# A change to a kernel

A Trainium2 kernel in Tile for eight cores. Each change is traced through the code before it is run; then its result is given, and at the end why.

## The inputs

From the reference program:

~~~python
kernel_name = 'mk_adj_resnorm_d2_adj_r2_33b544'
_drawn_inputs = setup_float32
def setup_float32(seed: int=0):
    np.random.seed(seed)
    _w = jnp.asarray
    def _rec_inputs():
        import jax
        import jax.numpy as jnp
        _gk = jax.random.key(0)
        x = -0.000929 + 1 * jax.random.normal(jax.random.fold_in(_gk, 1), (8192, 128), jnp.float32)
        _a = jax.random.bernoulli(jax.random.fold_in(_gk, 2), 0.000244141, (8192, 8192))
        _a = jnp.logical_or(_a, jnp.swapaxes(_a, -1, -2))
        _a = jnp.logical_or(_a, jnp.eye(8192, dtype=bool))
        _af = _a.astype(jnp.float32)
        _af = _af * jax.random.uniform(jax.random.fold_in(_gk, 3), (8192, 8192), jnp.float32, 0.05, 1)
        adj = _af
        return (x, adj)
    x, adj = _rec_inputs()
    def _L0_gnn_setup():
        import jax, jax.numpy as jnp
        import numpy as np
        N = 4096
        IN_DIM = 128
        OUT_DIM = 128
        key = jax.random.key(0)
        k1, k2, k3, k4 = jax.random.split(key, 4)
        X = jax.random.normal(k1, (N, IN_DIM), dtype=jnp.float32)
        A = jax.random.uniform(k2, (N, N), dtype=jnp.float32)
        limit = float(np.sqrt(6.0 / (IN_DIM + OUT_DIM)))
        W = jax.random.uniform(k3, (OUT_DIM, IN_DIM), dtype=jnp.float32, minval=-limit, maxval=limit)
        b = jnp.zeros((OUT_DIM,), dtype=jnp.float32)
        return {'X': X, 'A': A, 'W': W, 'b': b}
    _L0_gnn_all = _L0_gnn_setup()
    _L0_gnn_in = {k: v for k, v in _L0_gnn_all.items() if k in ('W', 'b')}
    del _L0_gnn_all
    def _L1_gnn_setup():
        import jax, jax.numpy as jnp
        import numpy as np
        N = 8192
        F_IN = 128
        F_OUT = 128
        K = 3
        key = jax.random.key(0)
        k1, k2, k3 = jax.random.split(key, 3)
        x = jax.random.normal(k1, (N, F_IN), dtype=jnp.float32)
        L_tilde = jax.random.normal(k2, (N, N), dtype=jnp.float32) / jnp.sqrt(jnp.float32(N))
        weight = jax.random.normal(k3, (K, F_IN, F_OUT), dtype=jnp.float32) * (1.0 / np.sqrt(F_IN))
        bias = jnp.zeros((F_OUT,), dtype=jnp.float32)
        return {'x': x, 'L_tilde': L_tilde, 'weight': weight, 'bias': bias}
    _L1_gnn_all = _L1_gnn_setup()
    _L1_gnn_in = {k: v for k, v in _L1_gnn_all.items() if k in ('weight', 'bias')}
    del _L1_gnn_all
    return {'x': x, 'adj': adj, 'L0_gnn_W': _L0_gnn_in['W'], 'L0_gnn_b': _L0_gnn_in['b'], 'L1_gnn_weight': _L1_gnn_in['weight'], 'L1_gnn_bias': _L1_gnn_in['bias']}
def setup_float32(seed=0):
    import zlib
    import numpy as np
    out = dict(_drawn_inputs(seed))
    spreads = {'L0_gnn_b': (0.0, 0.1), 'L1_gnn_bias': (0.0, 0.335)}
    factors = {}
    for name, (base, spread) in spreads.items():
        noise = np.random.default_rng([zlib.crc32(name.encode()), seed]).standard_normal(out[name].shape)
        drawn = base * np.exp(spread * noise) if base else spread * noise
        out[name] = jnp.asarray(drawn.astype(out[name].dtype))
    for name, factor in factors.items():
        out[name] = (out[name] * factor).astype(out[name].dtype)
    return out
def setup_inputs():
    return {k: jnp.asarray(v).astype(jnp.bfloat16) for k, v in setup_float32(0).items()}
~~~

## The kernel

This version passes the check below.

~~~python
import numpy as np
import concourse.bass as bass
import concourse.tile as tile
from concourse import mybir
BF = mybir.dt.bfloat16
F32 = mybir.dt.float32
AL = mybir.AluOpType
ACTF = mybir.ActivationFunctionType
ENG = mybir.EngineType
ALLC = [list(range(8))]
C8 = ("core_a", "core_b", "hbm")
def input_shard_spec():
    return {"x": (C8, None), "adj": (C8, None)}
def _consts():
    p = np.arange(128)
    sel = (p[:, None] % 32 == np.arange(32)[None, :]).astype(np.float32)
    idn = np.eye(128, dtype=np.float32)
    return np.concatenate([sel, idn], axis=1)
def kernel(tc, ins, outs):
    nc = tc.nc
    x, adj = ins["x"], ins["adj"]
    out = outs[0]
    PSUM = bass.MemoryType.PSUM
    adjv = adj[:, :].rearrange("(t g i e) (q k) -> t e g q i k", t=4, g=4, i=32, e=2, q=4, k=2048)
    xv = x[:, :].rearrange("(t p e) f -> p t (e f)", t=4, p=128, e=2)
    outv = out[:, :].rearrange("(c t p e) f -> t p c (e f)", c=8, t=4, p=128, e=2)
    ctab = nc.inline_tensor(_consts(), name="ctab")
    with (
        tc.sbuf_pool(name="keep", bufs=1) as keep,
        tc.sbuf_pool(name="sm", bufs=4) as sm,
        tc.sbuf_pool(name="big", bufs=2) as big,
        tc.tile_pool(name="acc", bufs=5, space=PSUM) as accp,
        tc.tile_pool(name="aux", bufs=3, space=PSUM) as auxp,
        tc.manual_schedule(engines={ENG.PE}),
    ):
        AT = [keep.tile([128, 32, 128], F32, name=f"at{m}") for m in range(8)]
        ATb = [a[:].bitcast(BF).rearrange("p b (i e) -> p b i e", e=2) for a in AT]
        base = keep.tile([128, 8, 128], F32, name="base")
        P1 = keep.tile([128, 8, 128], F32, name="P1")
        xo = keep.tile([128, 8, 128], BF, name="xo")
        cst = keep.tile([128, 160], F32, name="cst")
        idb = keep.tile([128, 128], BF, name="idb")
        wl0 = keep.tile([128, 128], BF, name="wl0")
        wT0 = keep.tile([128, 128], BF, name="wT0")
        wk = keep.tile([128, 3, 128], BF, name="wk")
        wcat = keep.tile([128, 4, 128], BF, name="wcat")
        b0 = keep.tile([128, 128], BF, name="b0")
        b1 = keep.tile([128, 128], BF, name="b1")
        dinv = keep.tile([128, 8], F32, name="dinv")
        one = keep.tile([128, 1], F32, name="one")
        mhalf = keep.tile([128, 1], F32, name="mhalf")
        eps = keep.tile([128, 1], F32, name="eps")
        sel, idf = cst[:, 0:32], cst[:, 32:160]
        def mms(acc, row, ks, src, first, last):
            t, e = row // 2, row % 2
            n = len(ks)
            for i, (a, m) in enumerate(ks):
                nc.tensor.matmul(
                    acc[t][:, e, :],
                    lhsT=ATb[row][:, 8 * (m // 2) + a, :, m % 2],
                    rhs=src(a, m),
                    start=(first and i == 0 and e == 0),
                    stop=(last and i == n - 1),
                    skip_group_check=True,
                )
        def stats(pre):
            st = sm.tile([128, 6], F32, name="st")
            mv = sm.tile([128, 2], F32, name="mv")
            rs = sm.tile([128, 2], F32, name="rs")
            nc.vector.bn_stats(out=st[:], in_=pre)
            nc.vector.bn_aggr(out=mv[:], in_=st[:])
            nc.scalar.activation(rs[:, 0:1], mv[:, 1:2], ACTF.Sqrt, bias=eps[:])
            nc.vector.reciprocal(out=rs[:, 1:2], in_=rs[:, 0:1])
            return mv, rs
        acc = [accp.tile([128, 2, 128], F32, tag="acc", name="acc") for t in range(4)]
        x1Ts = {}
        def boundary_a(m):
            x1b = big.tile([128, 128], BF, tag="x1b", name="x1b")
            pre = big.tile([128, 128], F32, tag="wpre", name="pre")
            nc.vector.scalar_tensor_tensor(
                out=pre[:], in0=acc[m // 2][:, m % 2, :], scalar=dinv[:, m : m + 1], in1=base[:, m, :],
                op0=AL.mult, op1=AL.add,
            )
            mv, rs = stats(pre[:])
            nc.vector.tensor_scalar(
                out=x1b[:], in0=pre[:], scalar1=mv[:, 0:1], scalar2=rs[:, 1:2], op0=AL.subtract, op1=AL.mult
            )
            px = auxp.tile([128, 128], BF, tag="aux", name="px1")
            nc.tensor.transpose(px[:], x1b[:], idb[:])
            x1Ts[m] = big.tile([128, 128], BF, tag="x1T", name="x1T")
            nc.vector.tensor_copy(out=x1Ts[m][:], in_=px[:])
        def boundary_b(m):
            pp = auxp.tile([128, 3, 128], F32, tag="aux", name="pp")
            nc.tensor.matmul(pp[:], lhsT=x1Ts[m][:], rhs=wcat[:, 0:3, :], start=True, stop=False, skip_group_check=True)
            nc.tensor.matmul(pp[:, 2, :], lhsT=x1Ts[m][:], rhs=wcat[:, 3, :], start=False, stop=True, skip_group_check=True)
            nc.scalar.copy(xo[:, m, :], pp[:, 0, :])
            nc.scalar.copy(P1[:, m, :], pp[:, 1, :])
            nc.vector.tensor_tensor(out=base[:, m, :], in0=pp[:, 2, :], in1=b1[:], op=AL.add)
        with tc.sbuf_pool(name="ph1", bufs=1) as ph1:
            nat = [ph1.tile([128, 2048], BF, name=f"nat{i}") for i in range(8)]
            Y = [ph1.tile([128, 8, 128], BF, name=f"Y{m}") for m in range(8)]
            junk = P1[:].rearrange("p a f -> p (a f)").bitcast(BF)
            ym = [ph1.tile([128, 128], BF, name=f"ym{m}") for m in range(8)]
            z = ph1.tile([128, 8, 128], F32, name="z")
            nc.scalar.dma_start(out=cst[:], in_=ctab[:, :])
            nc.scalar.dma_start(out=xo[:].rearrange("p (t e) f -> p t (e f)", e=2), in_=xv)
            nc.gpsimd.dma_start(out=wl0[:], in_=ins["L0_gnn_W"][:, :])
            nc.gpsimd.dma_start(out=wk[:], in_=ins["L1_gnn_weight"][:, :, :].rearrange("k f o -> f k o"))
            nc.gpsimd.dma_start(out=b0[:], in_=ins["L0_gnn_b"][:].rearrange("(o f) -> o f", o=1).to_broadcast([128, 128]))
            nc.gpsimd.dma_start(out=b1[:], in_=ins["L1_gnn_bias"][:].rearrange("(o f) -> o f", o=1).to_broadcast([128, 128]))
            nc.vector.memset(one[:], 1.0)
            nc.vector.memset(mhalf[:], -0.5)
            nc.vector.memset(eps[:], 1e-5)
            warm = sm.tile([128, 1], F32, name="warm")
            nc.scalar.activation(warm[:], one[:], ACTF.Sqrt)
            nc.vector.tensor_copy(out=idb[:], in_=idf)
            pw = auxp.tile([128, 128], BF, tag="aux", name="pw")
            nc.tensor.transpose(pw[:], wl0[:], idb[:])
            nc.vector.tensor_copy(out=wT0[:], in_=pw[:])
            for h in range(2):
                px = auxp.tile([128, 4, 128], BF, tag="aux", name="px")
                for j in range(4):
                    nc.tensor.transpose(px[:, j, :], xo[:, 4 * h + j, :], idb[:])
                xT = big.tile([128, 4, 128], BF, tag="w1k", name="xT")
                nc.vector.tensor_copy(out=xT[:], in_=px[:])
                pz = auxp.tile([128, 4, 128], F32, tag="aux", name="pz")
                for j in range(4):
                    nc.tensor.matmul(pz[:, j, :], lhsT=xT[:, j, :], rhs=wT0[:], start=True, stop=True)
                nc.vector.tensor_copy(out=z[:, 4 * h : 4 * h + 4, :], in_=pz[:])
            wd = big.tile([128, 128], F32, tag="wpre", name="wd")
            for d, s in ((0, 2), (1, 1)):
                nc.gpsimd.tensor_copy(out=wcat[:, d, :], in_=wk[:, s, :])
            nc.gpsimd.tensor_tensor(out=wd[:], in0=wk[:, 0, :], in1=wk[:, 2, :], op=AL.subtract)
            nc.gpsimd.tensor_tensor(out=wd[:], in0=wd[:], in1=idf, op=AL.add)
            nc.gpsimd.tensor_copy(out=wcat[:, 2, :], in_=wd[:])
            nc.gpsimd.tensor_tensor(out=wcat[:, 3, :], in0=wd[:], in1=wcat[:, 2, :], op=AL.subtract)
            for m in range(8):
                nc.gpsimd.tensor_tensor(out=base[:, m, :], in0=xo[:, m, :], in1=b0[:], op=AL.add)
            ysrc = lambda a, m: Y[m][:, a, :]
            started = set()
            def blk(r, k):
                mms(acc, r, [(a, k) for a in range(8)], ysrc, first=(r // 2 not in started), last=(k == 7))
                started.add(r // 2)
            def own(m):
                nc.tensor.matmul(
                    acc[m // 2][:, m % 2, :], lhsT=idb[:], rhs=ym[m][:], start=(m // 2 not in started), stop=False,
                    skip_group_check=True,
                )
                started.add(m // 2)
            def load_and_degree(m):
                t, e = m // 2, m % 2
                D = sm.tile([128, 4], F32, name="D")
                for g in range(4):
                    nt = nat[(4 * m + g) % 8]
                    ld = nc.sync.dma_start(out=nt[:], in_=adjv[t, e, g])
                    loads.append(ld.ins)
                    if len(loads) > AHEAD:
                        tc.add_manual_dep(
                            ld.ins, loads[-1 - AHEAD].name,
                            mybir.DependencyInfo(mybir.DependencyClass.Sync, mybir.DependencyReason.DATA),
                            reason="few loads in flight, so that a broadcast does not queue behind many",
                        )
                    def turn():
                        nc.vector.transpose(
                            out=AT[m][:, :, 32 * g : 32 * g + 32].rearrange("p b (h i) -> p b h i", h=2),
                            in_=nt[:].bitcast(F32).rearrange("p (h b i) -> p b h i", h=2, i=16),
                        )
                    if g == 3:
                        nc.vector.tensor_scalar(
                            out=nt[:], in0=nt[:], scalar1=1.0, scalar2=0.0,
                            op0=AL.mult, op1=AL.add, accum_out=D[:, g : g + 1],
                        )
                    else:
                        nc.scalar.activation(junk, nt[:], ACTF.Copy, accum_out=D[:, g : g + 1])
                    turn()
                pd = auxp.tile([128, 1], F32, tag="aux", name="pd")
                for g in range(4):
                    nc.tensor.matmul(
                        pd[32 * g : 32 * g + 32, :], lhsT=sel, rhs=D[:, g : g + 1], start=True, stop=True,
                        skip_group_check=True,
                    )
                return pd
            def make_y(m, pd):
                dg = sm.tile([128, 4], F32, name="dg")
                di = dinv[:, m : m + 1]
                if m < 7:
                    nc.vector.tensor_scalar(out=dg[:, 0:1], in0=pd[:], scalar1=1.0, scalar2=None, op0=AL.add)
                    nc.gpsimd.tensor_scalar(
                        out=dg[:, 1:2], in0=dg[:, 0:1], scalar1=0.0, scalar2=None, op0=AL.is_equal
                    )
                    nc.gpsimd.tensor_tensor(out=dg[:, 2:3], in0=dg[:, 0:1], in1=dg[:, 1:2], op=AL.add)
                    nc.gpsimd.tensor_tensor(out=dg[:, 3:4], in0=dg[:, 2:3], in1=mhalf[:], op=AL.pow)
                    nc.gpsimd.tensor_tensor(out=di, in0=dg[:, 3:4], in1=dg[:, 1:2], op=AL.subtract)
                    eng = nc.gpsimd
                else:
                    nc.vector.tensor_scalar(
                        out=dg[:, 0:1], in0=pd[:], scalar1=1.0, scalar2=0.0, op0=AL.add, op1=AL.is_equal
                    )
                    nc.vector.scalar_tensor_tensor(
                        out=dg[:, 1:2], in0=pd[:], scalar=1.0, in1=dg[:, 0:1], op0=AL.add, op1=AL.add
                    )
                    nc.vector.reciprocal(out=dg[:, 2:3], in_=dg[:, 1:2])
                    nc.scalar.activation(dg[:, 3:4], dg[:, 2:3], ACTF.Sqrt)
                    nc.vector.tensor_tensor(out=di, in0=dg[:, 3:4], in1=dg[:, 0:1], op=AL.subtract)
                    eng = nc.vector
                eng.tensor_scalar(
                    out=ym[m][:], in0=z[:, m, :], scalar1=di, scalar2=0.0, op0=AL.mult, op1=AL.add
                )
            AHEAD = 3
            loads = []
            hold = {5: 1, 6: 2}
            todo = []
            with tc.collective(replica_groups=ALLC, shared_outs=[y[:] for y in Y], sems=8) as cc:
                for m in range(8):
                    pd = load_and_degree(m)
                    with tc.high_priority():
                        make_y(m, pd)
                        cc.remote_dma_broadcast_einops(
                            Y[m][:], ym[m][:], remote_sem=cc.sems[m], repeat="R (a p) f -> S (R p) a f", sizes={"p": 16}
                        )
                    cc.wait_inc(cc.sems[m], 16, acquire=[Y[m][:]])
                    if m < 7:
                        todo += [(m, k) for k in range(m - 1)]
                        if m:
                            todo += [(r, m - 1) for r in range(m + 1)]
                        todo.append((m, None))
                        n = len(todo) - hold.get(m, 0)
                        for r, k in todo[:n]:
                            own(r) if k is None else blk(r, k)
                        todo = todo[n:]
                for r, k in todo + [(r, 6) for r in range(7)] + [(7, k) for k in range(2)]:
                    own(r) if k is None else blk(r, k)
                own(7)
                for r in range(4):
                    blk(r, 7)
                boundary_a(0)
                blk(4, 7)
                boundary_a(1)
                boundary_b(0)
                blk(5, 7)
                boundary_a(2)
                boundary_b(1)
                blk(6, 7)
                boundary_a(3)
                boundary_b(2)
                for k in range(2, 8):
                    blk(7, k)
                    if k % 2:
                        boundary_b(2 + k // 2)
                        boundary_a(3 + k // 2)
        with tc.sbuf_pool(name="ph2", bufs=1, reuse_waits="tile") as ph2:
            G = [ph2.tile([128, 8, 128], BF, name=f"G{t}") for t in range(8)]
            Q = [ph2.tile([128, 8, 256], BF, name=f"Q{t}") for t in range(4)]
            O = [ph2.tile([128, 8, 256], BF, name=f"O{t}") for t in range(4)]
            gsrc = lambda a, m: G[m][:, a, :]
            qsrc = lambda a, m: Q[m // 2][:, a, (m % 2) * 128 : (m % 2) * 128 + 128]
            acc2 = [accp.tile([128, 2, 128], F32, tag="acc", name="acc") for t in range(4)]
            al8 = lambda k: [(a, k) for a in range(8)]
            with tc.collective(replica_groups=ALLC, shared_outs=[g[:] for g in G], sems=8) as cc:
                def send(m):
                    cc.remote_dma_broadcast_einops(
                        G[m][:], xo[:, m, :], remote_sem=cc.sems[m], repeat="R (a p) f -> S (R p) a f", sizes={"p": 16}
                    )
                    cc.wait_inc(cc.sems[m], 16, acquire=[G[m][:]])
                for m in range(6):
                    send(m)
                for r in range(8):
                    mms(acc2, r, al8(0), gsrc, first=True, last=False)
                    if r == 0:
                        boundary_b(6)
                        send(6)
                    if r == 1:
                        boundary_a(7)
                    if r == 2:
                        boundary_b(7)
                        send(7)
                for k in range(1, 4):
                    for r in range(8):
                        mms(acc2, r, al8(k), gsrc, first=False, last=False)
            with tc.collective(replica_groups=ALLC, shared_outs=[g[:] for g in Q + O], sems=9) as cc:
                for t in range(4):
                    for r in (2 * t, 2 * t + 1):
                        for k in range(4, 8):
                            mms(acc2, r, al8(k), gsrc, first=False, last=(k == 7))
                    qm = big.tile([128, 2, 128], BF, tag="snd", name="qm")
                    nc.vector.scalar_tensor_tensor(
                        out=qm[:], in0=acc2[t][:], scalar=2.0, in1=P1[:, 2 * t : 2 * t + 2, :],
                        op0=AL.mult, op1=AL.add,
                    )
                    cc.remote_dma_broadcast_einops(
                        Q[t][:], qm[:].rearrange("p e f -> p (e f)"), remote_sem=cc.sems[t],
                        repeat="R (a p) f -> S (R p) a f", sizes={"p": 16},
                    )
                    cc.wait_inc(cc.sems[t], 16, acquire=[Q[t][:]])
                acc3 = [accp.tile([128, 2, 128], F32, tag="acc", name="acc") for t in range(4)]
                for k in range(4):
                    for r in range(8):
                        mms(acc3, r, al8(k), qsrc, first=(k == 0), last=False)
                def finish(rows, sem):
                    t = rows[0] // 2
                    om = big.tile([128, 2, 128], BF, tag="snd", name="om")
                    e0, e1 = rows[0] % 2, rows[-1] % 2 + 1
                    for r in rows:
                        pre = big.tile([128, 128], F32, tag="wpre", name="pre")
                        nc.vector.tensor_tensor(out=pre[:], in0=acc3[t][:, r % 2, :], in1=base[:, r, :], op=AL.add)
                        mv, rs = stats(pre[:])
                        nc.vector.tensor_scalar(
                            out=om[:, r % 2, :], in0=pre[:], scalar1=mv[:, 0:1], scalar2=rs[:, 1:2],
                            op0=AL.subtract, op1=AL.mult,
                        )
                    cc.remote_dma_broadcast_einops(
                        O[t][:, :, 128 * e0 : 128 * e1], om[:, e0:e1, :].rearrange("p e f -> p (e f)"),
                        remote_sem=sem, repeat="R p f -> S p R f",
                    )
                    cc.wait_inc(sem, 16, acquire=[O[t][:, :, 128 * e0 : 128 * e1]])
                for t in range(4):
                    for r in (2 * t, 2 * t + 1):
                        for k in range(4, 8):
                            mms(acc3, r, al8(k), qsrc, first=False, last=(k == 7))
                        if t == 3:
                            finish([r], cc.sems[4 + r - 3 if r == 7 else 7])
                    if t < 3:
                        finish([2 * t, 2 * t + 1], cc.sems[4 + t])
                    nc.sync.dma_start(out=outv[t], in_=O[t][:])
~~~

## The check

Each version is built for the chip and then run in the instruction-level simulator with its race detector on. The run must end, and the outputs must be finite and agree with the reference within bounds. A version can fail by a data race, a semaphore race, a deadlock, NaN or inf, wrong values, a read of memory that it has not written, or a refusal by the build. The simulator fills memory that was never written with NaN and refuses most reads of bytes that still belong to an earlier tile. Tile gives a tile its slot at its first write; tiles of one tag take their slots in the order in which the code first writes them, while other ready work may be reordered; a deadlock over slots is found when the kernel is built. The race detector takes semaphore waits and drains, with what follows from them, as order. Queue order serves between TensorE's matmuls and transposes, except in the row-tile case below; on another engine it does not order a compute instruction's write after an earlier compute instruction's read, whatever the distance. It also counts as data races, when nothing orders them, two engines on one PSUM bank and 32-partition quadrant, reads included; two matmuls from different row tiles of one tiling mode into one bank and quadrant; and two Pool instructions in which different Q7 cores both read or both write the same 16 partitions, the cores being counted from each operand's start partition. A wait on an engine's compute instruction covers its earlier compute instructions. Most reads of SBUF or PSUM bytes last written under another tensor's name are refused, padding included.

## Change 1, to the kernel above

~~~diff
--- before.py
+++ after.py
@@ -31,7 +31,7 @@
         tc.sbuf_pool(name="big", bufs=2) as big,
         tc.tile_pool(name="acc", bufs=5, space=PSUM) as accp,
         tc.tile_pool(name="aux", bufs=3, space=PSUM) as auxp,
-        tc.manual_schedule(engines={ENG.PE}),
+        tc.manual_schedule(engines={ENG.PE, ENG.DVE, ENG.Activation}),
     ):
         AT = [keep.tile([128, 32, 128], F32, name=f"at{m}") for m in range(8)]
         ATb = [a[:].bitcast(BF).rearrange("p b (i e) -> p b i e", e=2) for a in AT]
@@ -74,22 +74,31 @@
             return mv, rs
         acc = [accp.tile([128, 2, 128], F32, tag="acc", name="acc") for t in range(4)]
         x1Ts = {}
-        def boundary_a(m):
-            x1b = big.tile([128, 128], BF, tag="x1b", name="x1b")
-            pre = big.tile([128, 128], F32, tag="wpre", name="pre")
+        def b_norm(m):
+            pre = base[:, m, :]
             nc.vector.scalar_tensor_tensor(
-                out=pre[:], in0=acc[m // 2][:, m % 2, :], scalar=dinv[:, m : m + 1], in1=base[:, m, :],
+                out=pre, in0=acc[m // 2][:, m % 2, :], scalar=dinv[:, m : m + 1], in1=base[:, m, :],
                 op0=AL.mult, op1=AL.add,
             )
-            mv, rs = stats(pre[:])
+            st = sm.tile([128, 6], F32, name="st")
+            mv = sm.tile([128, 2], F32, name="mv")
+            rs = sm.tile([128, 2], F32, name="rs")
+            nc.vector.bn_stats(out=st[:], in_=pre)
+            nc.vector.bn_aggr(out=mv[:], in_=st[:])
+            nc.scalar.activation(rs[:, 0:1], mv[:, 1:2], ACTF.Sqrt, bias=eps[:])
+            x1Ts[m] = (pre, mv, rs)
+        def b_turn(m):
+            pre, mv, rs = x1Ts[m]
+            nc.vector.reciprocal(out=rs[:, 1:2], in_=rs[:, 0:1])
+            x1b = big.tile([128, 128], BF, tag="x1b", name="x1b")
             nc.vector.tensor_scalar(
-                out=x1b[:], in0=pre[:], scalar1=mv[:, 0:1], scalar2=rs[:, 1:2], op0=AL.subtract, op1=AL.mult
+                out=x1b[:], in0=pre, scalar1=mv[:, 0:1], scalar2=rs[:, 1:2], op0=AL.subtract, op1=AL.mult
             )
             px = auxp.tile([128, 128], BF, tag="aux", name="px1")
             nc.tensor.transpose(px[:], x1b[:], idb[:])
             x1Ts[m] = big.tile([128, 128], BF, tag="x1T", name="x1T")
-            nc.vector.tensor_copy(out=x1Ts[m][:], in_=px[:])
-        def boundary_b(m):
+            nc.scalar.copy(x1Ts[m][:], px[:])
+        def b_mix(m):
             pp = auxp.tile([128, 3, 128], F32, tag="aux", name="pp")
             nc.tensor.matmul(pp[:], lhsT=x1Ts[m][:], rhs=wcat[:, 0:3, :], start=True, stop=False, skip_group_check=True)
             nc.tensor.matmul(pp[:, 2, :], lhsT=x1Ts[m][:], rhs=wcat[:, 3, :], start=False, stop=True, skip_group_check=True)
@@ -172,19 +181,20 @@
                         )
                     else:
                         nc.scalar.activation(junk, nt[:], ACTF.Copy, accum_out=D[:, g : g + 1])
-                    turn()
+                    if 4 * m + g < 31:
+                        turn()
                 pd = auxp.tile([128, 1], F32, tag="aux", name="pd")
                 for g in range(4):
                     nc.tensor.matmul(
                         pd[32 * g : 32 * g + 32, :], lhsT=sel, rhs=D[:, g : g + 1], start=True, stop=True,
                         skip_group_check=True,
                     )
-                return pd
+                return pd, turn
             def make_y(m, pd):
                 dg = sm.tile([128, 4], F32, name="dg")
                 di = dinv[:, m : m + 1]
                 if m < 7:
-                    nc.vector.tensor_scalar(out=dg[:, 0:1], in0=pd[:], scalar1=1.0, scalar2=None, op0=AL.add)
+                    nc.scalar.activation(dg[:, 0:1], pd[:], ACTF.Identity, bias=one[:])
                     nc.gpsimd.tensor_scalar(
                         out=dg[:, 1:2], in0=dg[:, 0:1], scalar1=0.0, scalar2=None, op0=AL.is_equal
                     )
@@ -212,13 +222,15 @@
             todo = []
             with tc.collective(replica_groups=ALLC, shared_outs=[y[:] for y in Y], sems=8) as cc:
                 for m in range(8):
-                    pd = load_and_degree(m)
+                    pd, turn = load_and_degree(m)
                     with tc.high_priority():
                         make_y(m, pd)
                         cc.remote_dma_broadcast_einops(
                             Y[m][:], ym[m][:], remote_sem=cc.sems[m], repeat="R (a p) f -> S (R p) a f", sizes={"p": 16}
                         )
                     cc.wait_inc(cc.sems[m], 16, acquire=[Y[m][:]])
+                    if m == 7:
+                        turn()
                     if m < 7:
                         todo += [(m, k) for k in range(m - 1)]
                         if m:
@@ -228,26 +240,23 @@
                         for r, k in todo[:n]:
                             own(r) if k is None else blk(r, k)
                         todo = todo[n:]
-                for r, k in todo + [(r, 6) for r in range(7)] + [(7, k) for k in range(2)]:
+                for r, k in todo + [(r, 6) for r in range(7)]:
                     own(r) if k is None else blk(r, k)
+                rest = [(7, k) for k in range(8)]
+                for i in range(9):
+                    if i < 7:
+                        blk(i, 7)
+                        b_norm(i)
+                    if i >= 2:
+                        blk(*rest.pop(0))
+                    if i >= 3:
+                        b_mix(i - 3)
+                    if i >= 2:
+                        b_turn(i - 2)
                 own(7)
-                for r in range(4):
-                    blk(r, 7)
-                boundary_a(0)
-                blk(4, 7)
-                boundary_a(1)
-                boundary_b(0)
-                blk(5, 7)
-                boundary_a(2)
-                boundary_b(1)
-                blk(6, 7)
-                boundary_a(3)
-                boundary_b(2)
-                for k in range(2, 8):
-                    blk(7, k)
-                    if k % 2:
-                        boundary_b(2 + k // 2)
-                        boundary_a(3 + k // 2)
+                blk(*rest.pop(0))
+                b_norm(7)
+                b_mix(6)
         with tc.sbuf_pool(name="ph2", bufs=1, reuse_waits="tile") as ph2:
             G = [ph2.tile([128, 8, 128], BF, name=f"G{t}") for t in range(8)]
             Q = [ph2.tile([128, 8, 256], BF, name=f"Q{t}") for t in range(4)]
@@ -262,17 +271,14 @@
                         G[m][:], xo[:, m, :], remote_sem=cc.sems[m], repeat="R (a p) f -> S (R p) a f", sizes={"p": 16}
                     )
                     cc.wait_inc(cc.sems[m], 16, acquire=[G[m][:]])
-                for m in range(6):
+                for m in range(7):
                     send(m)
                 for r in range(8):
-                    mms(acc2, r, al8(0), gsrc, first=True, last=False)
-                    if r == 0:
-                        boundary_b(6)
-                        send(6)
+                    mms(acc2, r, al8(0), gsrc, first=(r % 2 == 0), last=False)
                     if r == 1:
-                        boundary_a(7)
-                    if r == 2:
-                        boundary_b(7)
+                        b_turn(7)
+                    if r == 3:
+                        b_mix(7)
                         send(7)
                 for k in range(1, 4):
                     for r in range(8):
@@ -301,11 +307,11 @@
                     om = big.tile([128, 2, 128], BF, tag="snd", name="om")
                     e0, e1 = rows[0] % 2, rows[-1] % 2 + 1
                     for r in rows:
-                        pre = big.tile([128, 128], F32, tag="wpre", name="pre")
-                        nc.vector.tensor_tensor(out=pre[:], in0=acc3[t][:, r % 2, :], in1=base[:, r, :], op=AL.add)
-                        mv, rs = stats(pre[:])
+                        pre = base[:, r, :]
+                        nc.vector.tensor_tensor(out=pre, in0=acc3[t][:, r % 2, :], in1=base[:, r, :], op=AL.add)
+                        mv, rs = stats(pre)
                         nc.vector.tensor_scalar(
-                            out=om[:, r % 2, :], in0=pre[:], scalar1=mv[:, 0:1], scalar2=rs[:, 1:2],
+                            out=om[:, r % 2, :], in0=pre, scalar1=mv[:, 0:1], scalar2=rs[:, 1:2],
                             op0=AL.subtract, op1=AL.mult,
                         )
                     cc.remote_dma_broadcast_einops(
~~~

### Trace

1. The hunks, in order.
 - `tc.manual_schedule` now holds DVE and Activation as well as PE.
 - `boundary_a` splits into `b_norm` (in place on `base[:, m, :]`, tags `st`, `mv`, `rs`) and `b_turn` (tags `x1b`, `aux`, `x1T`; the PSUM evacuation moves to ScalarE). `boundary_b` becomes `b_mix`.
 - The last `turn()` (m=7, g=3) is deferred, and `load_and_degree` returns it.
 - For m<7, pd+1 is formed by an ACT Identity instead of a DVE add.
 - The tail of phase 1 becomes a nine-trip loop over `rest`.
 - Phase 2 sends rows 0 to 6 first, then row 7 after r=3; `first=(r % 2 == 0)`.
 - `finish` works in place on `base`; tag `wpre` keeps only `wd`.

2. Fixed order on three engines: can an in-order engine wait for something later in the code? In the setup, `idb` waits for the `cst` load, `pw` for `wl0`, and `xT` for PE transposes, all earlier lines. In trip m, ACT runs three degree passes and then Identity on `pd`. `pd` needs D[:, 0:3] from ACT, D[:, 3] from the DVE `tensor_scalar`, and the preceding PE work. That PE work is the todo of trip m-1: blocks up to `Y[m-2]`, and `own(m-1)`. Each rests on broadcasts and Pool work of earlier trips. On another core the same holds one trip back, so the chain goes strictly backwards. No cycle here.

3. Loads: `nat[(4*m+g)%8]` at trip m waits for the readers of trip m-2, which are ACT passes (for g=3 the DVE `tensor_scalar`) and turns issued earlier. The dependency at distance 3 points to earlier loads. This closes.

4. Does the deferred closure carry the right values? `4 * m + g < 31` is false only at m=7, g=3. After the load loop `nt` is `nat[31 % 8]` = nat[7]. The matmul loop rebinds g, but it too ends at 3, so the closure still sees g=3 and m=7. It writes columns 96 to 127 of `AT[7]`. No load follows into nat[7]. The first reader of `AT[7]` is `blk(7, 0)`, popped at i=2, after `turn()` in the code. The write is tracked before the read.
 Does anything before the turn need it? `make_y(7)` needs `pd`, which rests on D and not on AT. So the DVE order make_y, turn has no loop.

5. Identity: `nc.scalar.activation(dg[:, 0:1], pd[:], ACTF.Identity, bias=one[:])` reads fp32 PSUM and writes SBUF, with a per-partition [128,1] bias. ACTIVATE computes func(scale·in+bias), so the result is pd+1. `one` was set by memset. ScalarE may read PSUM, and the Trainium skill (ScalarE: Activation LUTs) puts the cheap functions in every table set. The reading Pool instructions touch `dg`, in SBUF. `dg` has four slots, and trip m+4 waits on Pool readers of trip m. Legal.

6. Tail coverage. `rest` has k=0..7. Pops occur at i=2..8, seven of them (k=0..6); the last, k=7, comes after `own(7)`. Rows 0 to 6 get k=7 at i=0..6, and k=6 from the list before. The todo items held at m=6 are flushed by that list. Norms: 0..6 in the loop, 7 after. Turns: i-2 gives 0..6, and 7 in phase 2. Mixes: i-3 gives 0..5, then 6, then 7. Every row has one of each, in the order norm, turn, mix: row 0 at i=0, 2, 3; row 5 at i=5, 7, 8; row 6 at i=6, i=8, after the loop.

7. Are accumulations complete and starts right? `b_norm(i)` follows `blk(i, 7)`; row 6 by then has k=0..7 and `own(6)`. Row 7's `own(7)` now lies between k=6 and k=7, with start=False because `started` holds 3. Addition order alone changes. Bank 3 was started by row 6, e=0; row 7 then finds clear bits at its columns, overwrites with k=0 at i=2, and accumulates. Row 6's stop before row 7 ends does not matter: on hardware `last_mm` has no observable effect (the skill's PSUM page), and these matmuls pass `skip_group_check=True`.
 Does `b_norm(6)`'s read of acc[3] meet `blk(7, 4)` in that bank? Tile serialises any same-bank pair of two engines within a tensor, so PE waits for the read. The same covers b_norm(0) against blk(1, 7).

8. Tail order per engine. At i=5: PE runs blk(5,7), blk(7,3), mix(2), transpose(3). DVE runs norm(5), the `base` add of mix(2), then reciprocal and `x1b` of turn(3). ACT runs sqrt(5), two copies of mix(2), then copy x1T(3). Each operand comes from an earlier line, so all three queues follow one common order.

9. Slots. `aux` has three: before mix(2)'s pp come px(2), pp(1), px(1); the third back, px(1), was read at i=3 by ACT. For px(3) the third back is pp(1), read earlier at i=4. `x1T` has two: at turn(3) the live ones are at most 2 and 3, and x1T(1) was read by mix(1) at i=4. `mv` and `rs` have four: norms 3, 4 and 5 are live at i=5 before turn(3), three slots. `x1b` has two, read by transposes. No later reader is awaited.

10. In-place `base`: could a write overtake a read? The `scalar_tensor_tensor` reads and writes the same elements at the same addresses, so no shifted overlap exists. `pre` must live until the `x1b` write in `b_turn(m)`. `b_mix(m)` overwrites `base[:, m, :]` from pp, which needs x1T(m), px(m), and so x1b(m). That chain of waits orders the write after the read on DVE without resting on queue order. Does mv(4), at i=4, overwrite mv(0) under a pending read? The DVE add of mix(0) at i=3 waits on that same chain from x1b(0), so the read is over. `base` initial values come from Pool before; `idf` and `b1` are unchanged.

11. `nc.scalar.copy(x1Ts[m][:], px[:])` reads bf16 PSUM and writes bf16 SBUF, which is legal. `x1Ts[m]` is a tuple until `b_turn` unpacks it, then a tile before `b_mix` uses it.

12. Phase 2. `start=(first and i == 0 and e == 0)` gives the same starts as before: rows 0, 2, 4, 6. acc has five slots: acc2[0] takes the fifth, acc2[1..3] the banks of acc[0..2], whose readers norm(0..5) are earlier. acc[3] stays for norm(7), also earlier. `send(6)` follows mix(6), which wrote xo row 6. `b_turn(7)` follows r=1 and mix(7) follows r=3, before `send(7)`; `G[7]` is first needed in the next collective. Each semaphore is still sent and waited once per collective.
 Does the late turn disturb the space of ph2? Its nat[7] read precedes `blk(7, 0)`, and ph2 tiles wait on earlier tiles. Closed.

13. `finish`: `base[:, r, :]` becomes acc3 plus itself in place, is read by stats and the final scaling, and is not used again. Mix had written all eight rows. Values are unchanged.

14. How `high_priority` combines with the manual engines is not printed; the wrapped lines already stand in program order, so nothing printed needs a reordering. No fault was found. The riskiest new access is the in-place `pre` kept in `base` from `b_norm` to `b_turn`, closed by the x1b, px, x1T, pp chain ahead of the `base` add in `b_mix`. The forecast is a pass.

Verdict before the run: it passes the check (chance of passing: 85 in 100).

### Result

The version passed the check.

## Why change 1 passed

A near version deadlocked:

~~~text
concourse.bass_interp.DeadlockException: Deadlock detected!
Tile pre_880 (needed by I-881, InstTensorScalarPtr from kernel.py::79) is waiting for a slot of tag 'wpre' of pool 'big' (bufs=2); all of that tag's slots are held by pre_848, pre_864.
If the tiles on a line above must be live at the same time, raise bufs= for their tag or give some of them another tag.
Core 0, ins I-885, InstBNStats from kernel.py::86 deadlocked waiting for instruction I-881, InstTensorScalarPtr from kernel.py::79 to complete in instruction I-885
Core 0, ins I-886, InstBNStatsAggregate from kernel.py::87 deadlocked waiting for instruction I-885, InstBNStats from kernel.py::86 to complete in instruction I-886
[cut]
~~~

From that version to this one:

~~~diff
--- before.py
+++ after.py
@@ -76,7 +76,7 @@
         x1Ts = {}
         def b_norm(m):
-            pre = big.tile([128, 128], F32, tag="wpre", name="pre")
+            pre = base[:, m, :]
             nc.vector.scalar_tensor_tensor(
-                out=pre[:], in0=acc[m // 2][:, m % 2, :], scalar=dinv[:, m : m + 1], in1=base[:, m, :],
+                out=pre, in0=acc[m // 2][:, m % 2, :], scalar=dinv[:, m : m + 1], in1=base[:, m, :],
                 op0=AL.mult, op1=AL.add,
             )
@@ -84,5 +84,5 @@
             mv = sm.tile([128, 2], F32, name="mv")
             rs = sm.tile([128, 2], F32, name="rs")
-            nc.vector.bn_stats(out=st[:], in_=pre[:])
+            nc.vector.bn_stats(out=st[:], in_=pre)
             nc.vector.bn_aggr(out=mv[:], in_=st[:])
             nc.scalar.activation(rs[:, 0:1], mv[:, 1:2], ACTF.Sqrt, bias=eps[:])
@@ -93,5 +93,5 @@
             x1b = big.tile([128, 128], BF, tag="x1b", name="x1b")
             nc.vector.tensor_scalar(
-                out=x1b[:], in0=pre[:], scalar1=mv[:, 0:1], scalar2=rs[:, 1:2], op0=AL.subtract, op1=AL.mult
+                out=x1b[:], in0=pre, scalar1=mv[:, 0:1], scalar2=rs[:, 1:2], op0=AL.subtract, op1=AL.mult
             )
             px = auxp.tile([128, 128], BF, tag="aux", name="px1")
@@ -308,9 +308,9 @@
                     e0, e1 = rows[0] % 2, rows[-1] % 2 + 1
                     for r in rows:
-                        pre = big.tile([128, 128], F32, tag="wpre", name="pre")
-                        nc.vector.tensor_tensor(out=pre[:], in0=acc3[t][:, r % 2, :], in1=base[:, r, :], op=AL.add)
-                        mv, rs = stats(pre[:])
+                        pre = base[:, r, :]
+                        nc.vector.tensor_tensor(out=pre, in0=acc3[t][:, r % 2, :], in1=base[:, r, :], op=AL.add)
+                        mv, rs = stats(pre)
                         nc.vector.tensor_scalar(
-                            out=om[:, r % 2, :], in0=pre[:], scalar1=mv[:, 0:1], scalar2=rs[:, 1:2],
+                            out=om[:, r % 2, :], in0=pre, scalar1=mv[:, 0:1], scalar2=rs[:, 1:2],
                             op0=AL.subtract, op1=AL.mult,
                         )
~~~

The change pins DVE to code order and splits each boundary, so a row's sum `pre`, not yet normalised, must stay alive from `b_norm(m)` until `b_turn(m)`, for rows 0 to 6 two trips later. In trip i the code calls `b_norm(i)` before `b_turn(i - 2)`, so three rows are live at once. That is where it could most easily have broken. `pre = base[:, m, :]` keeps it right: each row uses its own eighth of a `keep` tile and needs no rotating slot. The sum reads and writes the same elements, and `b_mix(m)` refills that slice only after x1b, px and x1T of the same row, so the old value is finished with.

The near version took `pre` from `big` with tag `wpre` and `bufs=2`. Rows 0 and 1 held both slots. Row 2's `scalar_tensor_tensor` needed a third, which only the read in `b_turn(0)`, later in DVE's fixed order, could free. The message says this: `pre_880` waits while `pre_848` and `pre_864` hold all slots, and the bn_stats behind it waits in turn. The rule, from the message and the code, is that a tile freed only by a later instruction of the same fixed-order engine cannot be waited for. The other tags fit: `mv` and `rs` have four slots, with three rows live.

On a chip. No chip run of this version is shown, and a pass in the simulator leaves that open.

The trace in hindsight. The forecast was right. Steps 9 and 10 decided it: the slot count and the in-place chain on `base`. Step 9 counted the tags that remain but did not say that a rotating `pre` would need three slots. Step 5 stands: the skill's page names relu, copy, identity and abs as the functions present in every set. Step 12 stands too: acc2[0] takes the free fifth slot and acc2[1..3] take those of acc[0..2], so acc[3] is left alone. Step 2 is false in one detail: `hold` puts off `own(5)` and `own(6)` by a trip, so in trips 6 and 7 the PE work ahead of `pd` does not include `own(m-1)`. That leaves fewer waits, and the step's conclusion holds. The result settles the doubt on `high_priority` beside manual engines for this build.

To carry over. When an engine is put in fixed code order and a stage is split across loop trips, count for each rotating tag the tiles live at the next first write; where that write too is on that engine, a tile whose last reader stands later on it needs, in that order, a slot or place of its own.
